# A change to a kernel

A Trainium2 kernel in raw Bass. Each change is traced through the code before it is run; then its result is given, and at the end why.

## The inputs

The reference program's inputs, by name, type and shape:

~~~text
L0_attn_x: float32 [4, 512, 256]
L0_attn_W_K: float32 [16, 128, 256]
L0_attn_W_Q: float32 [16, 128, 256]
L0_attn_W_V: float32 [16, 128, 256]
L0_attn_W_O: float32 [256, 2048]
L0_ffn_weight: float32 [256, 256]
L0_ffn_bias: float32 [256]
L1_attn_in_proj_w: float32 [256, 8512]
L1_attn_conv_w: float32 [4352, 4]
L1_attn_conv_b: float32 [4352]
L1_attn_dt_bias: float32 [64]
L1_attn_A_log: float32 [64]
L1_attn_D_param: float32 [64]
L1_attn_norm_w: float32 [4096]
L1_attn_out_proj_w: float32 [4096, 256]
L1_ffn_gate_w: float32 [704, 256]
L1_ffn_up_w: float32 [704, 256]
L1_ffn_down_w: float32 [256, 704]
L1_ffn_gate_s: float32 [704]
L1_ffn_up_s: float32 [704]
L1_ffn_down_s: float32 [256]
~~~

## The kernel

This version passes the check below. Parts that the changes do not touch are left out, as marked.

~~~python
from contextlib import ExitStack
import concourse.bass as bass
from concourse import mybir
F32 = mybir.dt.float32
BF16 = mybir.dt.bfloat16
F32R = mybir.dt.float32r
ALU = mybir.AluOpType
ACT = mybir.ActivationFunctionType
AX_X = mybir.AxisListType.X
P = 128
EPS = 1e-5
TAPS = 4
def two_layers(nc, x, wqkv, wo_t, w0, b0, w_pair, w_out, w_bc, w_dt, conv_par, dt_bias, a_log,
# ... lines 14 to 16 left out
    NT = S // P
    KT = D // P
    NPAIR = w_pair.shape[0]
# ... lines 20 to 25 left out
    W = NT * P
# ... lines 27 to 30 left out
    with ExitStack() as ctx:
        def sb(name, shape, dt=F32):
            return ctx.enter_context(nc.sbuf_tensor(name, shape, dt))
        def sem(name):
            return ctx.enter_context(nc.semaphore(name))
        bank = [ctx.enter_context(nc.psum_tensor(f"bank{i}", [P, 512], F32)) for i in range(8)]
        ident = sb("ident", [P, P])
        ident_bf = sb("ident_bf", [P, P], BF16)
        causal_bf = sb("causal_bf", [P, P], BF16)
        upto = sb("upto", [P, P])
        after = sb("after", [P, P])
# ... lines 42 to 83 left out
        mix = shared[:, 0:n_mix].rearrange("p (a h w) -> p a h w", a=2, h=2)
# ... lines 85 to 92 left out
        xs = place[:, 0:2 * W].rearrange("p (a w) -> p a w", a=2)
# ... lines 94 to 109 left out
        cb = sb("cb", [P, NT, P])
# ... lines 111 to 151 left out
        s_exp_done = sem("exp_done")
# ... lines 153 to 173 left out
        s_tap1 = sem("tap1")
        s_tap2 = sem("tap2")
        s_taps_done = sem("taps_done")
        s_conv_tanh = sem("conv_tanh")
        s_conv_silu = sem("conv_silu")
        s_b_turned = sem("b_turned")
        s_b_ev = sem("b_ev")
        s_cb_done = sem("cb_done")
        s_cb_ev = sem("cb_ev")
        s_dec_done = sem("dec_done")
        s_dec_ready = sem("dec_ready")
# ... lines 185 to 190 stand in the diff
        s_carried = sem("carried")
        s_x_turned = sem("x_turned")
        s_xdt_ready = sem("xdt_ready")
        s_xw_ready = sem("xw_ready")
        s_state_done = sem("state_done")
        s_state_ev = sem("state_ev")
        s_grow_ev = sem("grow_ev")
        s_off_done = sem("off_done")
        s_off_scaled = sem("off_scaled")
        s_base_done = sem("base_done")
        s_diag_done = sem("diag_done")
# ... lines 202 to 212 left out
        s_ffn_silu = sem("ffn_silu")
        s_ffn_hid = sem("ffn_hid")
        s_ffn_out = sem("ffn_out")
        s_res_ready = sem("res_ready")
        s_y_done = sem("y_done")
# ... lines 218 to 223 left out
        s_out_ready = sem("out_ready")
        s_q_hi = sem("q_hi")
        s_k_hi = sem("k_hi")
        s_v_hi = sem("v_hi")
        s_pt_a_hi = sem("pt_a_hi")
        s_pt_b_hi = sem("pt_b_hi")
        s_pt_c_hi = sem("pt_c_hi")
        s_cum_done = sem("cum_done")
        s_cum_ev = sem("cum_ev")
        s_cum_hi = sem("cum_hi")
        s_cum_split = sem("cum_split")
        s_cum_turned = sem("cum_turned")
# ... lines 236 to 243 stand in the diff
        s_w_in1 = sem("w_in1")
        s_out_in0 = sem("out_in0")
# ... lines 246 to 255 stand in the diff
            return bank[bk][:].rearrange("p (t a e) -> p a t e", t=NT // 2, a=2)
        block = ctx.enter_context(nc.Block())
        FFN_BANKS = ((3, 4), (5, 7))
        N_EARLY, N_LATE = 8, 9
        NCONST = 8
        @block.sync
        def _(sp):
            early = [
                (w0_sb[:], w0), (conv_sb[:], conv_par), (exp_a[:], a_log.unsqueeze(0).to_broadcast([P, MH])),
                (gs_sb[:], gate_s), (us_sb[:], up_s), (ds_bc[:], down_s.unsqueeze(0).to_broadcast([P, D])),
                (dw_sb[:, 0:FT - 1, :], down_t[0:(FT - 1) * P, :].rearrange("(f p) d -> p f d", p=P)),
                (dw_sb[0:FR, FT - 1, :], down_t[(FT - 1) * P:F, :]),
            ]
            late = [
                (b0_bc[:], b0.unsqueeze(0).to_broadcast([P, D])), (wo_sb[:], wo_t), (wbc_sb[:], w_bc), (wdt_sb[:], w_dt),
                (dtb_bc[:], dt_bias.unsqueeze(0).to_broadcast([P, MH])), (d_sb[:], d_col), (norm_sb[:], norm_col),
# ... lines 272 to 283 left out
            def out_load(b, n, par):
                sp.wait_ge(s_out_ready, b * NPAIR + n + 1)
                sp.dma_start(raw_out[:, par, :], w_out[bass.ds(n, 1), :, :].rearrange("h p d -> p (h d)")).then_inc(out_in[par], 16)
            def sequence(b, last):
# ... lines 288 to 302 left out
                sp.wait_ge(s_y_done, b + 2)
# ... lines 304 to 316 left out
        def _(pool):
            for free, n in POOL_CREDITS:
                pool.sem_inc(free, n)
            pool.memset(ident[:], 0.0).then_inc(s_consts, 1)
            pool.memset(upto[:], 1.0).then_inc(s_consts, 1)
            pool.memset(after[:], 1.0).then_inc(s_consts, 1)
            pool.memset(ones[:], 1.0).then_inc(s_consts, 1)
            pool.memset(causal_bf[:], 0.0).then_inc(s_consts, 1)
            pool.memset(minus_half[:], -0.5).then_inc(s_consts, 1)
            pool.memset(ident_bf[:], 0.0).then_inc(s_consts, 1)
            pool.wait_ge(s_consts, 7)
            for t in (ident, ident_bf):
                pool.affine_select(out=t[:], in_=t[:], compare_op=ALU.not_equal, fill=1.0, base=0,
                                   pattern=[[-1, P]], channel_multiplier=1)
            pool.affine_select(out=upto[:], in_=upto[:], compare_op=ALU.is_ge, fill=0.0, base=0,
                               pattern=[[1, P]], channel_multiplier=-1)
            pool.affine_select(out=after[:], in_=after[:], compare_op=ALU.is_ge, fill=0.0, base=-1,
                               pattern=[[-1, P]], channel_multiplier=1)
            pool.affine_select(out=causal_bf[:], in_=causal_bf[:], compare_op=ALU.is_ge, fill=-1e10, base=0,
                               pattern=[[-1, P]], channel_multiplier=1).then_inc(s_consts, 1)
            def rstd_of(g, t0, t1):
                pool.wait_ge(s_ln_var, g + 1)
                pool.tensor_tensor(rstd[:, t0:t1], var_eps[:, t0:t1], minus_half[:, t0:t1], ALU.pow).then_inc(s_ln_rstd, 1)
            def split_low(slot, par, width):
                pool.wait_ge(s_w_hi, slot + 1)
                pool.tensor_tensor(w_r_flat[par][1][:, 0:width], raw[:, par, 0:width],
# ... lines 343 to 349 stand in the diff
                                   dec[:, 0:NT - 1, bass.ds(n * 2, 2)].unsqueeze(3).to_broadcast([P, NT - 1, 2, HD]),
                                   ALU.mult).then_inc(s_xw_ready, 1)
            def carry_states(b, n):
                N = b * NPAIR + n
                pool.wait_ge(s_state_ev, N + 2)
                for c in range(1, NT - 1):
                    if c > 1:
                        pool.wait_ge(s_carried, N * 4 + c * 2 - 2)
                    pool.tensor_tensor(carry[:].rearrange("p (h q) -> p h q", h=2),
                                       state[:, c - 1, :].rearrange("p (h q) -> p h q", h=2),
                                       dec[:, NT - 2 + c, bass.ds(n * 2, 2)].unsqueeze(2).to_broadcast([P, 2, HD]),
                                       ALU.mult).then_inc(s_carried, 1)
                    pool.wait_ge(s_carried, N * 4 + c * 2 - 1)
                    pool.tensor_tensor(state[:, c, :], state[:, c, :], carry[:], ALU.add).then_inc(s_carried, 1)
            def pick_heads(b, n, par):
                pool.tensor_tensor(pick[:, par, :], ident[:, bass.ds(n * 2, 2)], ident[:, bass.ds(n * 2 + MH, 2)],
# ... lines 366 to 369 left out
            def add_squares(b, n):
                N = b * NPAIR + n
                pool.wait_ge(s_squared, N + 2)
                pool.wait_ge(s_summed, N + b + 1)
                pool.tensor_tensor(sumsq[:], sumsq[:], square, ALU.add).then_inc(s_summed, 1)
            def normalised(b, first=False):
                rstd_of(b * 3, 0, NT)
                if not first:
                    x_bias(b)
            def x_bias(b):
                pool.wait_ge(s_late, 16 * N_LATE)
                pool.wait_ge(s_ln_xn, b * 3 + 1)
                pool.tensor_tensor(x_sb[:], x_sb[:], b0_bc[:].unsqueeze(1).to_broadcast([P, NT, D]), ALU.add).then_inc(s_x_bias, 1)
# ... lines 383 to 386 left out
            def sequence(b, last):
                with pool.Fori(1, NH // 2) as i:
                    for par in range(2):
                        split_low(b * SLOTS + i * 2 + par, par, 3 * D)
                pool.wait_ge(s_ss_done, b + 1)
                rstd_of(b * 3 + 1, 0, NT - 1)
                pool.memset(sumsq[:], 0.0).then_inc(s_summed, 1)
                rstd_of(b * 3 + 2, NT - 1, NT)
                pick_heads(b, 0, 0)
                pick_heads(b, 1, 1)
                xn_low(b * 2 + 1)
                split_low(b * SLOTS + NH, 0, 2 * D)
# ... lines 399 to 405 stand in the diff
                        split_low(b * SLOTS + NH + n + 2, par, 2 * D)
                    elif not last:
# ... lines 408 to 425 stand in the diff
                pool.tensor_tensor(rms[:], ms_eps[:], minus_half[:], ALU.pow).then_inc(s_rms_ready, 1)
            normalised(0, first=True)
            xn_low(0)
            for h in range(2):
                split_low(h, h, 3 * D)
            x_bias(0)
            with pool.Fori(0, NB - 1) as b:
                sequence(b, False)
            sequence(NB - 1, True)
        @block.tensor
        def _(pe):
            for free, n in PE_CREDITS:
                pe.sem_inc(free, n)
            mm = pe.matmul
            def mm3(out, w, m, start, stop, **kw):
                for i, (a, b) in enumerate(((0, 1), (1, 0), (0, 0))):
                    ins = mm(out, lhsT=w(a), rhs=m(b), start=(start and i == 0), stop=(stop and i == 2), **kw)
                return ins
            pe.wait_ge(s_consts, NCONST)
            def turn_norm(g, tiles, banks):
                pe.wait_ge(s_ln_xn, g + 1)
                for d in range(KT):
                    for t in tiles:
                        ins = pe.transpose(bank[banks[d]][:, t * P:(t + 1) * P], xn[:, t, d * P:(d + 1) * P], ident[:])
# ... lines 450 to 472 left out
            def score(b, h, par):
# ... lines 474 to 476 left out
                pe.wait_ge(s_exp_done, N + 1)
                for q, bk, at in ((3, 2, 0), (2, 3, 0), (0, 3, 384), (1, 4, 0)):
                    w = (q + 1) * P
                    mm3(bank[bk][:, at:at + w], lambda i: q_r[:, i, q * P:(q + 1) * P], lambda i: k_r[:, i, 0:w], True, True)
                    mm(bank[bk][:, at + w - P:at + w], lhsT=ident_bf[:], rhs=causal_bf[:], start=False, stop=True,
                       skip_group_check=True).then_inc(s_scores_done, 1)
            def turn_probs(b, h, par):
                N = b * NH + h
                pe.wait_ge(s_norm_done, N + 1)
                pe.wait_ge(s_y_done, b + 1)
# ... lines 487 to 489 left out
                for q in range(NT):
                    ins = pe.transpose(bank[5][:, q * P:(q + 1) * P], prob[:, par, P_AT[q]:P_AT[q] + P], ident[:])
                ins.then_inc(s_turned_a, 1)
                pe.wait_ge(s_pt_b, N + 1)
                for k, q in ((1, 1), (1, 2), (1, 3), (3, 3)):
                    at = PT_AT[k] - PT_AT[1] + (q - k) * P
                    ins = pe.transpose(bank[6][:, at:at + P], prob[:, par, P_AT[q] + k * P:P_AT[q] + (k + 1) * P], ident[:])
                ins.then_inc(s_turned_b, 1)
                pe.wait_ge(s_z_ev, N + 1)
                for q in (2, 3):
                    ins = pe.transpose(bank[7][:, (q - 2) * P:(q - 1) * P], prob[:, par, P_AT[q] + 2 * P:P_AT[q] + 3 * P], ident[:])
                ins.then_inc(s_turned_c, 1)
            def weigh_values(b, h, par):
# ... lines 503 to 507 left out
                for k in range(NT):
                    ins = mm3(bank[7][:, k * P:W], lambda i: v_r[:, par, i, k, :], lambda i: prob_r[:, i, PT_AT[k]:PT_AT[k] + W - k * P],
                              k == 0, True, skip_group_check=True)
# ... lines 511 to 513 left out
            def out_heads(t, heads):
                for h in heads:
                    mm(bank[t][:, 0:D], lhsT=z_t[:, h, t * P:(t + 1) * P], rhs=wo_sb[:, h, :], start=(h == 0), stop=False)
            def attention_out(b):
                for t, first in ((2, 0), (0, NH - 2), (1, NH - 2), (3, 0)):
                    out_heads(t, range(first, NH - 2))
                    pe.wait_ge(s_z_ev, (b + 1) * NH + 1)
                    out_heads(t, range(NH - 2, NH))
                    for k in range(KT):
                        ins = mm(bank[t][:, 0:D], lhsT=xn_t[:, k, t * P:(t + 1) * P], rhs=w0_t[:, k, :],
                                 start=False, stop=(k == KT - 1))
                    ins.then_inc(s_attn_out, 1)
            def ffn_hidden(b, f):
                m = P if f < FT - 1 else FR
                pe.wait_ge(s_ffn_hid, b * FT + f + 1)
                for w, bk, done in ((gw_sb, FFN_BANKS[f % 2][0], s_ffn_gate), (uw_sb, FFN_BANKS[f % 2][1], s_ffn_up)):
                    for k in range(KT):
                        ins = mm(bank[bk][0:m, :], lhsT=w[:, k, f * P:f * P + m], rhs=xn_t[:, k, :], start=(k == 0), stop=(k == KT - 1))
                    ins.then_inc(done, 1)
            def ffn_down(b):
                pe.wait_ge(s_ffn_hid, (b + 1) * FT + 2)
                for t in range(NT):
                    for f in range(FT):
                        m = P if f < FT - 1 else FR
                        ins = mm(out_tile(FFN_BANKS[1], t), lhsT=f_hid[0:m, f, t * P:(t + 1) * P], rhs=dw_sb[0:m, f, :],
                                 start=(f == 0), stop=(f == FT - 1))
                ins.then_inc(s_ffn_out, 1)
            def mamba_start(b):
                for t in range(NT):
                    for k in range(KT):
                        ins = mm(bank[2][:, t * MH:(t + 1) * MH], lhsT=xn_t[:, k, t * P:(t + 1) * P], rhs=wdt_sb[:, k, :],
                                 start=(k == 0), stop=(k == KT - 1))
                ins.then_inc(s_dt_done, 1)
                for i in range(2):
                    for k in range(KT):
                        ins = mm(bank[i][:], lhsT=wbc_sb[:, k, i * P:(i + 1) * P], rhs=xn_t[:, k, :], start=(k == 0), stop=(k == KT - 1))
# ... lines 550 to 552 left out
                for i, (part, c) in enumerate([(after, c) for c in range(NT - 1)] + [(ones, c) for c in range(1, NT - 1)]):
                    ins = mm(bank[2][:, i * MH:(i + 1) * MH], lhsT=part[:], rhs=da[:, c, 0, :], start=True, stop=True)
                ins.then_inc(s_dec_done, 1)
                for t in range(NT):
                    ins = mm(bank[6][:, t * P:(t + 1) * P], lhsT=da[:, t, :, :].rearrange("p a h -> p (a h)"), rhs=upto[:],
# ... lines 558 to 560 left out
                pe.wait_ge(s_conv_silu, b * (NPAIR + 2) + 3)
                for t in range(NT):
                    ins = pe.transpose(bank[0][:, t * P:(t + 1) * P], b_t[:, t * P:(t + 1) * P], ident[:])
                ins.then_inc(s_b_turned, 1)
                for t in range(NT):
                    ins = mm(bank[1][:, t * P:(t + 1) * P], lhsT=b_t[:, t * P:(t + 1) * P], rhs=c_t[:, t * P:(t + 1) * P],
# ... lines 567 to 570 left out
                for t in range(NT):
                    ins = pe.transpose(bank[6][:, t * P:(t + 1) * P], cum[:, t * P:(t + 1) * P], ident[:])
                ins.then_inc(s_cum_turned, 1)
                ffn_hidden(b, 2)
                pe.wait_ge(s_xn_lo, (b * 2 + 2) * KT)
                pe.wait_ge(s_cb_ev, b + 1)
                project_x(b, 0, 0)
                ffn_hidden(b, 3)
                ffn_hidden(b, 4)
                ffn_hidden(b, 5)
                pe.wait_ge(s_b_ev, b + 1)
                project_gate(b, 0, 0)
                pe.wait_ge(s_dec_ready, b + 1)
                pe.wait_ge(s_cum_neg_ready, b + 1)
                pe.wait_ge(s_ffn_hid, b * FT + 7)
                spread_cum(b, 0, 0)
                ffn_down(b)
                mask_cum(b, 0)
            def project_x(b, n, par):
                N = b * NPAIR + n
                pe.wait_ge(s_w_ready, b * SLOTS + NH + n + 3)
                pe.wait_ge(s_taps_done, N + b * 2 + 2)
# ... lines 593 to 603 stand in the diff
                ins.then_inc(s_cum_spread, 1)
            def mask_cum(b, n):
                pe.wait_ge(s_grow_ev, b * NPAIR + n + 1)
                for h, done in ((0, s_cum0_done), (1, s_cum1_done)):
                    mm(bank[3 + h][:].rearrange("p (t i) -> p t i", t=NT), lhsT=causal_bf[:],
                       rhs=ident_bf[:].unsqueeze(1).to_broadcast([P, NT, P]), start=False, stop=True,
                       skip_group_check=True).then_inc(done, 1)
# ... lines 611 to 619 stand in the diff
                pe.wait_ge(s_xw_ready, N + 1)
                pe.wait_ge(s_off_scaled, N + 1)
                for c in range(NT - 1):
                    ins = mm(bank[2][:, c * P:(c + 1) * P], lhsT=b_sb[:, c, :], rhs=x_w[:, c, :], start=True, stop=True)
                ins.then_inc(s_state_done, 1)
            def off_block(b, n, par):
                N = b * NPAIR + n
                pe.wait_ge(s_carried, (N + 1) * 4)
                for c in range(1, NT):
                    ins = mm(bank[2][:, (c - 1) * P:c * P], lhsT=state[:, c - 1, :], rhs=c_t[:, c * P:(c + 1) * P], start=True, stop=True)
# ... lines 630 to 637 stand in the diff
                        ins = mm(bank[5][h * HD:(h + 1) * HD, c * P:(c + 1) * P], lhsT=x_dt[:, par, c, h * HD:(h + 1) * HD],
                                 rhs=mix[:, par, h, c * P:(c + 1) * P], start=True, stop=True)
                ins.then_inc(s_diag_done, 1)
            def project_out(b, n, par, first, last):
                N = b * NPAIR + n
                pe.wait_ge(s_hid_split, N + 2)
                pe.wait_ge(s_out_ready, N + 3)
                for t in range(NT):
                    ins = mm3(out_tile((6, 7), t), lambda i: hid_r[:, par, i, t * P:(t + 1) * P], lambda i: wo_r[:, par, i, :],
                              first and t % 2 == 0, last, skip_group_check=True)
                ins.then_inc(s_projected, 1)
            def first_qk(b):
                project_qk(b, 0, 0, lows=b * 2 * KT)
            def sequence(b, last):
                def head(h, par, more):
                    if more:
# ... lines 654 to 657 left out
                    if more:
                        score(b, h + 1, 1 - par)
                    weigh_values(b, h, par)
                    if more and par == 1:
# ... lines 662 to 672 left out
                out_heads(1, range(NH - 2))
                weigh_values(b, NH - 1, 1)
                attention_out(b)
                turn_norm(b * 3 + 1, range(NT - 1), (0, 1))
                turn_norm(b * 3 + 2, (NT - 1,), (0, 1)).then_inc(s_ln_turned, 1)
                pe.wait_ge(s_ln_xnt, b * 2 + 2)
                pe.wait_ge(s_xnt_half, b * 2 + 2)
                mamba_start(b)
                pe.wait_ge(s_res_ready, b + 1)
                if not last:
                    turn_norm(b * 3 + 3, range(NT), (6, 7)).then_inc(s_ln_turned, 1)
# ... lines 684 to 704 stand in the diff
                pair(1, 1, True, before=1)
                if not last:
                    pe.wait_ge(s_ln_xnt, b * 2 + 3)
                    pe.wait_ge(s_xnt_half, b * 2 + 3)
                pair(2, 0, True)
                pair(3, 1, True)
                with pe.Fori(2, NPAIR // 2 - 1) as i:
                    for par in range(2):
                        pair(i * 2 + par, par, True)
                pair(NPAIR - 2, 0, True)
                pair(NPAIR - 1, 1, False)
# ... lines 716 to 726 left out
                for t in range(NT):
                    ins = mm(bank[5][:, t:t + 1], lhsT=sumsq[:, t * P:(t + 1) * P], rhs=ones[:, 0:1], start=True, stop=True)
# ... lines 729 to 735 left out
            for o in range(KT):
                for k in range(KT):
                    ins = pe.transpose(bank[5][:, k * D + o * P:k * D + (o + 1) * P], w0_sb[:, o, k * P:(k + 1) * P], ident[:])
# ... lines 739 to 744 left out
        def _(act):
            for free, n in ACT_CREDITS:
                act.sem_inc(free, n)
            A = act.activation
            def copy_out(dst, src, done):
                A(dst, src, ACT.Copy).then_inc(done, 1)
            def high_out(dst, src, ready, count, done):
                act.wait_ge(ready, count)
                A(dst, src, ACT.Copy).then_inc(done, 1)
# ... lines 754 to 759 left out
            def w_high(slot, par, width):
                act.wait_ge(w_in[par], (slot - par + 2) * 8)
                A(w_r_flat[par][0][:, 0:width], raw[:, par, 0:width], ACT.Copy).then_inc(s_w_hi, 1)
            def exps(b, h, par):
                N = b * NH + h
                act.wait_ge(s_bias_done, N + 1)
                for q, bk, at in ((3, 2, 0), (2, 3, 0), (0, 3, 384), (1, 4, 0)):
                    w = (q + 1) * P
                    ins = A(prob[:, par, P_AT[q]:P_AT[q] + w], bank[bk][:, at:at + w], ACT.Exp,
                            bias=bias[:, par, q:q + 1], scale=SCALE, accum_out=total[:, par, q:q + 1])
                ins.then_inc(s_exp_done, 1)
# ... lines 771 to 776 left out
            def xn_high(k):
                act.wait_ge(s_ln_xnt, k + 1)
                act.wait_ge(s_xnt_half, k + 1)
                A(xn_r[:, 0, :, :], xn_t[:], ACT.Copy).then_inc(s_xn_hi, 1)
            def out_high(b, n, par):
                N = b * NPAIR + n
                act.wait_ge(out_in[par], (N - par + 2) * 8)
                act.wait_ge(s_projected, N + 1)
                A(wo_r[:, par, 0, :], raw_out[:, par, :], ACT.Copy, scale=norm_sb[:, bass.ds(n, 1)]).then_inc(s_out_hi, 1)
            def hid_high(b, n, par):
                N = b * NPAIR + n
                act.wait_ge(s_hid_ready, N + 2)
                act.wait_ge(s_projected, N + 1)
                A(hid_r[:, par, 0, :], hid, ACT.Copy).then_inc(s_hid_hi, 1)
            def squares(b, n):
# ... lines 792 to 794 left out
                A(square, hid, ACT.Square).then_inc(s_squared, 1)
            def gate_tanh(b, n, par):
                N = b * NPAIR + n
                act.wait_ge(s_w_used, b * NPAIR + n + 1)
                act.wait_ge(s_gate_ready, N + 1)
                A(gate_th[:], bank[0][:], ACT.Tanh, scale=0.5).then_inc(s_gate_tanh, 1)
            def tap_now(k, ch, src):
                act.wait_ge(s_conv_silu, k + 1)
                A(conv_acc[:], src, ACT.Identity, bias=conv_sb[:, ch, TAPS:TAPS + 1],
                  scale=conv_sb[:, ch, TAPS - 1:TAPS]).then_inc(s_tap0, 1)
            def conv_tanh(k):
                act.wait_ge(s_taps_done, k + 1)
                A(conv_th[:], conv_acc[:], ACT.Tanh).then_inc(s_conv_tanh, 1)
# ... lines 808 to 810 left out
            def ffn_tanh(b, f):
                m = P if f < FT - 1 else FR
                act.wait_ge(s_ffn_gate, b * FT + f + 1)
                act.wait_ge(s_ffn_silu, b * FT + f + 1)
                A(f_th[0:m, f % 2, :], bank[FFN_BANKS[f % 2][0]][0:m, :], ACT.Tanh, scale=gs_sb[0:m, f:f + 1]).then_inc(s_ffn_tanh, 1)
# ... lines 816 to 818 left out
            def sequence(b, last):
                def head(h, par, more, ahead):
                    if ahead and par == 1:
                        act.wait_ge(s_v_done, b * NH + h + 1)
                        w_high(b * SLOTS + h + 2, par, 3 * D)
                    if more:
# ... lines 825 to 828 left out
                    if ahead and par == 0:
                        act.wait_ge(s_v_done, b * NH + h + 2)
                        w_high(b * SLOTS + h + 2, par, 3 * D)
                    if more:
# ... lines 833 to 842 left out
                K = b * (NPAIR + 2)
                act.wait_ge(s_dt_absed, b + 1)
                A(dt_sb[:], dt_tmp[:], ACT.Exp, scale=-1.0).then_inc(s_dt_exp, 1)
                act.wait_ge(s_bc_done, b * 2 + 1)
                tap_now(K, NPAIR, bank[0][:])
                act.wait_ge(s_dt_exp, b + 1)
                A(dt_tmp[:], dt_sb[:], ACT.Ln, bias=1.0).then_inc(s_dt_ln, 1)
                conv_tanh(K)
                ffn_tanh(b, 0)
                act.wait_ge(s_bc_done, b * 2 + 2)
                tap_now(K + 1, NPAIR + 1, bank[1][:])
                xn_high(b * 2 + 1)
                conv_tanh(K + 1)
                act.wait_ge(s_dec_done, b + 1)
                A(dec[:].rearrange("p c h -> p (c h)"), bank[2][:, 0:(2 * NT - 3) * MH], ACT.Exp).then_inc(s_dec_ready, 1)
# ... lines 858 to 866 left out
                pair_conv_start(b, 0)
                conv_tanh(K + 2)
                ffn_tanh(b, 3)
                ffn_tanh(b, 4)
                ffn_tanh(b, 5)
                gate_tanh(b, 0, 0)
                def decays(n, par):
                    N = b * NPAIR + n
                    act.wait_ge(s_cum_spread, N + 1)
                    for h in range(2):
                        ins = A(grow[h * HD:(h + 1) * HD, par, 0:W - P], bank[3 + h][h * HD:(h + 1) * HD, P:W], ACT.Exp)
                    ins.then_inc(s_grow_ev, 1)
# ... lines 879 to 885 stand in the diff
                mixes(0, 0, 0)
                mixes(0, 0, 1)
                if not last:
                    xn_half(b * 2 + 2, 6)
                def pair(n, par, more, ahead, first=False):
                    N = b * NPAIR + n
                    if more:
                        pair_conv_start(b, n + 1)
                    if ahead:
                        act.wait_ge(s_w_used, N + 1)
                        w_high(b * SLOTS + NH + n + 2, par, 2 * D)
                    elif not last:
                        act.wait_ge(s_w_used, N + 1)
                        w_high((b + 1) * SLOTS + par, par, 3 * D)
# ... lines 900 to 925 stand in the diff
                    for par in range(2):
                        pair(i * 2 + par, par, True, True)
                pair(NPAIR - 2, 0, True, False)
                pair(NPAIR - 1, 1, False, False)
                if not last:
                    v_high(b + 1, 0, 0, 0)
                hid_high(b, NPAIR - 1, 1)
                squares(b, NPAIR - 1)
                if not last:
                    exps(b + 1, 0, 0)
# ... lines 936 to 943 left out
            A(exp_a[:], exp_a[:], ACT.Exp).then_inc(s_setup_act, 1)
# ... lines 945 to 949 left out
        def _(dve):
            for free, n in DVE_CREDITS:
                dve.sem_inc(free, n)
            stt = dve.scalar_tensor_tensor
            tt = dve.tensor_tensor
            ts = dve.tensor_scalar
            def low_of(dst, src, high, ready, count, done):
                dve.wait_ge(ready, count)
                tt(dst, src, high.bitcast(F32), ALU.subtract).then_inc(done, 1)
# ... lines 959 to 970 left out
            def ln_apply(g, src, tiles):
                dve.wait_ge(s_ln_rstd, g + 1)
                for t in tiles:
                    ins = ts(xn[:, t, :], src[:, t, :], meanvar[:, t, 0:1], rstd[:, t:t + 1], ALU.subtract, ALU.mult)
# ... lines 975 to 985 left out
            def probs_low(b, h):
                N = b * NH + h
                for lo, up, bk, ready, done in ((0, 512, 5, s_pt_a_hi, s_pt_a), (512, 1024, 6, s_pt_b_hi, s_pt_b), (1024, NP, 7, s_pt_c_hi, s_pt_c)):
                    low_of(prob_r[:, 1, lo:up], bank[bk][:, 0:up - lo], prob_r[:, 0, lo:up], ready, N + 1, done)
            def maxima(b, h, par):
# ... lines 991 to 997 left out
                ts(bias[:, par, :], neg_max[:, par, :], SCALE, None, ALU.mult).then_inc(s_bias_done, 1)
            def normalise(b, h, par):
                N = b * NH + h
                dve.wait_ge(s_exp_done, N + 2)
                dve.reciprocal(inv_total[:, par, :], total[:, par, :]).then_inc(s_inv_done, 1)
                dve.wait_ge(s_inv_done, N + 1)
                for q in range(NT):
                    pr = prob[:, par, P_AT[q]:P_AT[q] + (q + 1) * P]
                    ins = ts(pr, pr, inv_total[:, par, q:q + 1], None, ALU.mult)
                ins.then_inc(s_norm_done, 1)
            def pair_gate(b, n, par):
                N = b * NPAIR + n
                dve.wait_ge(s_gate_tanh, N + 1)
                stt(out=gate[:, par, :], in0=gate_th[:], scalar=1.0, in1=bank[0][:], op0=ALU.add, op1=ALU.mult).then_inc(s_gate_ready, 1)
            def conv_tap(k, ch, src, back):
                dve.wait_ge((s_tap0, s_tap1, s_tap2)[back - 1], k + 1)
                stt(out=conv_acc[:, back:W], in0=src[:, 0:W - back], scalar=conv_sb[:, ch, TAPS - 1 - back:TAPS - back],
                    in1=conv_acc[:, back:W], op0=ALU.mult, op1=ALU.add).then_inc((s_tap1, s_tap2, s_taps_done)[back - 1], 1)
            def conv_taps(k, ch, src):
                for back in range(1, TAPS):
                    conv_tap(k, ch, src, back)
            def conv_end(k, dst):
                dve.wait_ge(s_conv_tanh, k + 1)
                stt(out=dst, in0=conv_th[:], scalar=1.0, in1=conv_acc[:], op0=ALU.add, op1=ALU.mult).then_inc(s_conv_silu, 1)
            def ffn_hid(b, f):
# ... lines 1023 to 1026 left out
                dve.wait_ge(s_ffn_hid, N + 1)
                stt(out=f_silu[0:m, f % 2, :], in0=f_th[0:m, f % 2, :], scalar=1.0, in1=bank[o][0:m, :], op0=ALU.add, op1=ALU.mult).then_inc(s_ffn_silu, 1)
                dve.wait_ge(s_ffn_silu, N + 3)
                dve.wait_ge(s_ffn_up, N + 1)
                stt(out=f_hid[0:m, f, :], in0=bank[u][0:m, :], scalar=us_sb[0:m, f:f + 1], in1=f_silu[0:m, f % 2, :], op0=ALU.mult, op1=ALU.mult).then_inc(s_ffn_hid, 1)
# ... lines 1032 to 1037 left out
            def sequence(b, last):
                def head(h, par, more):
                    N = b * NH + h
                    if more:
# ... lines 1042 to 1045 left out
                    if more:
# ... lines 1047 to 1050 left out
                    if more:
# ... lines 1052 to 1062 left out
                for i, t in enumerate((2, 0, 1, 3)):
                    dve.wait_ge(s_attn_out, b * NT + i + 1)
                    tt(x2[:, t, :], bank[t][:, 0:D], x_sb[:, t, :], ALU.add).then_inc(s_x2_done, 1)
# ... lines 1066 to 1073 left out
                K = b * (NPAIR + 2)
                dve.wait_ge(s_dt_done, b + 1)
                tt(dt_raw[:], bank[2][:, 0:NT * MH].rearrange("p (t h) -> p t h", t=NT),
                   dtb_bc[:].unsqueeze(1).to_broadcast([P, NT, MH]), ALU.add).then_inc(s_dt_biased, 1)
                dve.wait_ge(s_dt_biased, b + 1)
                stt(out=wide(dt_tmp), in0=wide(dt_raw), scalar=-1.0, in1=wide(dt_raw), op0=ALU.mult, op1=ALU.max).then_inc(s_dt_absed, 1)
                conv_taps(K, NPAIR, bank[0])
                dve.wait_ge(s_dt_ln, b + 1)
                stt(out=wide(dt_sb), in0=wide(dt_raw), scalar=0.0, in1=wide(dt_tmp), op0=ALU.max, op1=ALU.add).then_inc(s_dt_ready, 1)
                dve.wait_ge(s_dt_ready, b + 1)
                for i in range(2):
                    ins = stt(out=da[:, :, i, :], in0=dt_sb[:], scalar=-1.0, in1=exp_a[:].unsqueeze(1).to_broadcast([P, NT, MH]),
                              op0=ALU.mult, op1=ALU.mult)
                ins.then_inc(s_da_ready, 1)
                conv_end(K, b_t[:])
                ffn_hid(b, 0)
                conv_taps(K + 1, NPAIR + 1, bank[1])
                conv_end(K + 1, c_t[:])
                dve.wait_ge(s_cum_hi, b + 1)
                dve.tensor_copy(cum, bank[6][:]).then_inc(s_cum_ev, 1)
                low_of(cum_r[MH:P, :], bank[6][MH:P, :], cum_r[MH:P, :], s_cum_hi, b + 1, s_cum_split)
                ffn_hid(b, 1)
                dve.wait_ge(s_cb_done, b + 1)
                dve.tensor_copy(cb[:].rearrange("p t i -> p (t i)"), bank[1][:]).then_inc(s_cb_ev, 1)
                dve.wait_ge(s_cum_turned, b + 1)
                ts(cum_neg[:], bank[6][:].rearrange("p (t h) -> p t h", t=NT)[:, :, 0:MH], -1.0, None, ALU.mult).then_inc(s_cum_neg_ready, 1)
                ffn_hid(b, 2)
                conv_taps(K + 2, 0, bank[1])
                conv_end(K + 2, xs[:, 0, :])
                for f in range(3, FT):
                    ffn_hid(b, f)
                pair_gate(b, 0, 0)
                if not last:
                    first_layernorm(b + 1)
                dve.wait_ge(s_ffn_out, b + 1)
                for i in range(2):
                    part = x2[:, 2 * i:2 * i + 2, :].rearrange("p t d -> p (t d)")
                    ins = tt(part, bank[FFN_BANKS[1][i]][:], part, ALU.add)
# ... lines 1112 to 1114 left out
                def out_low(n, par):
                    dve.wait_ge(s_out_hi, b * NPAIR + n + 1)
                    stt(out=wo_r[:, par, 1, :], in0=raw_out[:, par, :], scalar=norm_sb[:, bass.ds(n, 1)],
                        in1=wo_r[:, par, 0, :].bitcast(F32), op0=ALU.mult, op1=ALU.subtract).then_inc(s_out_ready, 1)
                def tail(n, par):
                    N = b * NPAIR + n
                    def base():
                        dve.wait_ge(s_diag_done, N + 1)
                        stt(out=y, in0=xs[:, par, :], scalar=d_sb[:, n:n + 1] if isinstance(n, int) else d_sb[:, bass.ds(n, 1)],
                            in1=bank[5][:], op0=ALU.mult, op1=ALU.add).then_inc(s_base_done, 1)
                    def off():
                        dve.wait_ge(s_off_done, N + 2)
                        dve.wait_ge(s_grow_ev, N + 1)
                        tt(y_in[:], bank[2][:, 0:W - P], grow[:, par, 0:W - P], ALU.mult).then_inc(s_off_scaled, 1)
                    def total_y():
                        dve.wait_ge(s_off_scaled, N + 2)
                        dve.wait_ge(s_base_done, N + 2)
                        tt(y[:, P:W], y[:, P:W], y_in[:], ALU.add).then_inc(s_y_ready, 1)
                    def gated():
                        dve.wait_ge(s_y_ready, N + 1)
                        dve.wait_ge(s_squared, N + 1)
                        dve.wait_ge(s_hid_split, N + 1)
# ... lines 1137 to 1143 stand in the diff
                    if not first:
# ... lines 1145 to 1180 stand in the diff
                    for par in range(2):
                        pair(i * 2 + par, par, True)
                pair(NPAIR - 2, 0, True)
                pair(NPAIR - 1, 1, False)
                out_low(NPAIR - 1, 1)
                if not last:
                    v_low(b + 1, 0, 0, 0)
                for step in tail(NPAIR - 1, 1):
                    step()
                if not last:
                    maxima(b + 1, 0, 0)
                dve.wait_ge(s_ss_done, b + 2)
                ts(ms_eps[:], bank[5][:, 0:NT], 1.0 / (NPAIR * P), 4 * EPS, ALU.mult, ALU.add).then_inc(s_ms_ready, 1)
# ... lines 1194 to 1198 left out
                for t in range(NT):
                    ins = stt(out=x2[:, t, :], in0=bank[6 + t // 2][:, (t % 2) * D:(t % 2 + 1) * D], scalar=rms[:, t:t + 1],
                              in1=x2[:, t, :], op0=ALU.mult, op1=ALU.add)
                ins.then_inc(s_y_done, 1)
# ... lines 1203 to 1211 left out
            ts(w0_sign[:], w0_sb[:], 0.0, 2.0, ALU.is_ge, ALU.mult).then_inc(s_setup_dve, 1)
            dve.wait_ge(s_setup_dve, 2)
            ts(w0_sign[:], w0_sign[:], -1.0, 1.0 / D, ALU.add, ALU.mult).then_inc(s_setup_sign, 1)
            dve.wait_ge(s_setup_sign, 1)
            for o in range(KT):
                ins = stt(out=w0_t[:, o, :], in0=w0_sign[:, o, :], scalar=w0_abs[:, o:o + 1], in1=w0_sb[:, o, :], op0=ALU.mult, op1=ALU.subtract)
            ins.then_inc(s_setup_sign, 1)
            dve.wait_ge(s_setup_sign, 2)
            tt(w0_sb[:], w0_t[:], w0_sb[:], ALU.add).then_inc(s_setup_dve, 1)
            dve.wait_ge(s_setup_pe, 1)
            dve.tensor_copy(w0_t[:].rearrange("p k d -> p (k d)"), bank[5][:]).then_inc(s_setup_dve, 1)
            ts(conv_sb[:], conv_sb[:], 0.5, None, ALU.mult)
            ts(gs_sb[:], gs_sb[:], 0.5, None, ALU.mult).then_inc(s_setup_dve, 1)
            dve.wait_ge(s_setup_dve, 5)
            tt(us_sb[:], us_sb[:], gs_sb[:], ALU.mult)
            tt(dw_sb[:, 0:FT - 1, :], dw_sb[:, 0:FT - 1, :], ds_bc[:].unsqueeze(1).to_broadcast([P, FT - 1, D]), ALU.mult)
            tt(dw_sb[0:FR, FT - 1, :], dw_sb[0:FR, FT - 1, :], ds_bc[0:FR, :], ALU.mult).then_inc(s_setup_dve, 1)
# ... lines 1229 to 1286 left out
~~~

## The check

Each version is built for the chip and then run in the instruction-level simulator with its race detector on. The run must end, and the outputs must be finite and agree with the reference within bounds. A version can fail by a data race, a semaphore race, a deadlock, NaN or inf, wrong values, a read of memory that it has not written, or a refusal by the build. The simulator fills memory that was never written with NaN and refuses most reads of bytes that still belong to an earlier tile.

## Change 1, to the kernel above

~~~diff
--- before.py
+++ after.py
@@ -185,6 +185,8 @@
         s_xc_done = sem("xc_done")
         s_gate_tanh = sem("gate_tanh")
         s_gate_ready = sem("gate_ready")
+        s_cum0_done = sem("cum0_done")
+        s_cum1_done = sem("cum1_done")
         s_mix_exp0 = sem("mix_exp0")
         s_mix_exp1 = sem("mix_exp1")
         s_mix_ready = sem("mix_ready")
@@ -236,8 +238,6 @@
         s_cum_neg_ready = sem("cum_neg_ready")
         s_pick_ready = sem("pick_ready")
         s_cum_spread = sem("cum_spread")
-        s_cum0_done = sem("cum0_done")
-        s_cum1_done = sem("cum1_done")
         s_hid_hi = sem("hid_hi")
         s_hid_split = sem("hid_split")
         s_w_in0 = sem("w_in0")
@@ -246,10 +246,11 @@
         s_out_in1 = sem("out_in1")
         w_in, out_in = (s_w_in0, s_w_in1), (s_out_in0, s_out_in1)
         PE_CREDITS = ((s_z_done, 1), (s_state_done, 1), (s_off_done, 1), (s_projected, 2), (s_ss_done, 1))
-        ACT_CREDITS = ((s_exp_done, 1), (s_state_ev, 1), (s_mix_exp1, 1))
+        ACT_CREDITS = ((s_exp_done, 1), (s_state_ev, 1))
         DVE_CREDITS = ((s_k_ev, 1), (s_v_ev, 1), (s_pt_a, 1), (s_pt_b, 1), (s_z_ev, 1), (s_x2_done, 1), (s_gate_ready, 1),
                        (s_conv_silu, 1), (s_off_scaled, 1), (s_base_done, 1), (s_hid_ready, 1),
-                       (s_ffn_silu, 2), (s_ffn_hid, 2), (s_y_done, 1), (s_out_ready, 2))
+                       (s_ffn_silu, 2), (s_ffn_hid, 2), (s_y_done, 1), (s_out_ready, 2), (s_mix_ready, 1),
+                       (s_xdt_ready, 1))
         POOL_CREDITS = ((s_hid_split, 1), (s_squared, 1), (s_w_ready, 2), (s_stored, 16))
         SLOTS = NH + NPAIR
         def v_half(bk):
@@ -343,7 +344,7 @@
                                    w_r_flat[par][0][:, 0:width].bitcast(F32), ALU.subtract).then_inc(s_w_ready, 1)
             def weigh_x(b, n, par):
                 N = b * NPAIR + n
-                pool.wait_ge(s_xdt_ready, N + 1)
+                pool.wait_ge(s_xdt_ready, N + 2)
                 pool.wait_ge(s_state_done, N + 1)
                 pool.tensor_tensor(x_w.rearrange("p c (h q) -> p c h q", h=2),
                                    x_dt[:, par, 0:NT - 1, :].rearrange("p c (h q) -> p c h q", h=2),
@@ -399,7 +400,7 @@
                 split_low(b * SLOTS + NH + 1, 1, 2 * D)
                 if not last:
                     normalised(b + 1)
-                def pair(n, par, ahead, first=False):
+                def pair(n, par, ahead, before=2):
                     weigh_x(b, n, par)
                     if ahead:
                         pick_heads(b, n + 2, par)
@@ -408,18 +409,20 @@
                         split_low((b + 1) * SLOTS + par, par, 3 * D)
                         if par == 0:
                             xn_low(b * 2 + 2)
+                    if before > 1:
+                        add_squares(b, n - 2)
                     carry_states(b, n)
-                    if not first:
+                    if before > 0:
                         hid_low(b, n - 1, 1 - par)
-                        add_squares(b, n - 1)
                 pool.wait_ge(s_dec_ready, b + 1)
-                pair(0, 0, True, first=True)
-                pair(1, 1, True)
+                pair(0, 0, True, before=0)
+                pair(1, 1, True, before=1)
                 with pool.Fori(1, NPAIR // 2 - 1) as i:
                     for par in range(2):
                         pair(i * 2 + par, par, True)
                 pair(NPAIR - 2, 0, False)
                 pair(NPAIR - 1, 1, False)
+                add_squares(b, NPAIR - 2)
                 hid_low(b, NPAIR - 1, 1)
                 add_squares(b, NPAIR - 1)
                 pool.wait_ge(s_ms_ready, b + 1)
@@ -593,11 +596,12 @@
                 project(bank[1][:], par, 1).then_inc(s_xc_done, 1)
             def project_gate(b, n, par):
                 pe.wait_ge(s_gate_ready, b * NPAIR + n + 1)
+                pe.wait_ge(s_xdt_ready, b * NPAIR + n + 1)
                 project(bank[0][:], par, 0).then_inc(s_w_used, 1)
             def spread_cum(b, n, par):
                 N = b * NPAIR + n
                 pe.wait_ge(s_pick_ready, N + 1)
-                pe.wait_ge(s_mix_exp1, N + 1)
+                pe.wait_ge(s_mix_ready, N + 1)
                 for h in range(2):
                     ins = mm(bank[3 + h][:], lhsT=pick[:, par, h:h + 1].to_broadcast([P, P]), rhs=cum_r[:],
                              start=True, stop=True)
@@ -611,9 +615,9 @@
             def turn_x(b, n, par):
                 N = b * NPAIR + n
                 pe.wait_ge(s_conv_silu, N + b * 2 + 4)
-                pe.wait_ge(s_mix_exp0, N + 1)
+                pe.wait_ge(s_gate_ready, N + 2)
                 for t in range(NT):
-                    ins = pe.transpose(bank[3][:, t * P:(t + 1) * P], xs[:, par, t * P:(t + 1) * P], ident[:])
+                    ins = pe.transpose(bank[0][:, t * P:(t + 1) * P], xs[:, par, t * P:(t + 1) * P], ident[:])
                 ins.then_inc(s_x_turned, 1)
             def make_states(b, n, par):
                 N = b * NPAIR + n
@@ -630,8 +634,8 @@
                 ins.then_inc(s_off_done, 1)
             def in_block(b, n, par):
                 N = b * NPAIR + n
-                pe.wait_ge(s_mix_ready, N + 1)
-                pe.wait_ge(s_xdt_ready, N + 1)
+                pe.wait_ge(s_mix_ready, N + 2)
+                pe.wait_ge(s_xdt_ready, N + 2)
                 pe.wait_ge(s_base_done, N + 1)
                 for c in range(NT):
                     for h in range(2):
@@ -684,21 +688,20 @@
                 def pair(n, par, more, before=2):
                     turn_x(b, n, par)
                     if not more and not last:
-                        pe.wait_ge(s_gate_ready, (b + 1) * NPAIR + 1)
+                        pe.wait_ge(s_xdt_ready, (b + 1) * NPAIR + 1)
                         pe.wait_ge(s_taps_done, (b + 1) * (NPAIR + 2))
                         first_qk(b + 1)
                     if more:
                         project_x(b, n + 1, 1 - par)
+                        project_gate(b, n + 1, 1 - par)
                     if before > 0:
                         off_block(b, n - 1, 1 - par)
                     if more:
-                        pe.wait_ge(s_xdt_ready, b * NPAIR + n + 1)
                         spread_cum(b, n + 1, 1 - par)
                     if before > 1:
                         project_out(b, n - 2, par, isinstance(n, int) and n == 2, False)
                     if more:
                         mask_cum(b, n + 1)
-                        project_gate(b, n + 1, 1 - par)
                     make_states(b, n, par)
                     in_block(b, n, par)
                 pair(0, 0, True, before=0)
@@ -879,7 +882,7 @@
                 def mixes(n, par, h):
                     act.wait_ge((s_cum0_done, s_cum1_done)[h], b * NPAIR + n + 1)
                     for c in range(NT):
-                        ins = A(mix[:, par, h, c * P:(c + 1) * P], bank[3 + h][:, c * P:(c + 1) * P], ACT.Exp,
+                        ins = A(bank[3 + h][:, c * P:(c + 1) * P], bank[3 + h][:, c * P:(c + 1) * P], ACT.Exp,
                                 bias=cum_neg[:, c, bass.ds(n * 2 + h, 1)])
                     ins.then_inc((s_mix_exp0, s_mix_exp1)[h], 1)
                 decays(0, 0)
@@ -900,26 +903,23 @@
                         if par == 1:
                             qk_high(b + 1, 0)
                     if more:
+                        gate_tanh(b, n + 1, 1 - par)
                         act.wait_ge(s_off_scaled, N + 1)
                         decays(n + 1, 1 - par)
                         if not ahead and not last:
                             act.wait_ge(s_w_used, N + 2)
                             xn_high(b * 2 + 2)
+                        conv_tanh(K + n + 3)
                         mixes(n + 1, 1 - par, 0)
-                    if not first:
-                        hid_high(b, n - 1, 1 - par)
-                    if more:
-                        conv_tanh(K + n + 3)
                     act.wait_ge(s_state_done, N + 2)
                     act.wait_ge(s_off_done, N + 1)
                     copy_out(state[:].rearrange("p c q -> p (c q)"), bank[2][:, 0:W - P], s_state_ev)
                     if more:
-                        gate_tanh(b, n + 1, 1 - par)
-                    out_high(b, n, par)
-                    if more:
                         mixes(n + 1, 1 - par, 1)
                     if not first:
+                        hid_high(b, n - 1, 1 - par)
                         squares(b, n - 1)
+                    out_high(b, n, par)
                 pair(0, 0, True, True, first=True)
                 pair(1, 1, True, True)
                 with act.Fori(1, NPAIR // 2 - 1) as i:
@@ -1137,7 +1137,7 @@
                         tt(hid, y, gate[:, par, :], ALU.mult).then_inc(s_hid_ready, 1)
                     return base, off, total_y, gated
                 def mixed(par, h):
-                    return tt(mix[:, par, h, :], mix[:, par, h, :], cb[:].rearrange("p t i -> p (t i)"), ALU.mult)
+                    return tt(mix[:, par, h, :], bank[3 + h][:], cb[:].rearrange("p t i -> p (t i)"), ALU.mult)
                 def pair(n, par, more, first=False):
                     N = b * NPAIR + n
                     ch = n + 1 if isinstance(n, int) else bass.ds(n + 1, 1)
@@ -1145,36 +1145,33 @@
                         base, off, total_y, gated = tail(n - 1, 1 - par)
                         dve.wait_ge(s_hid_ready, N)
                         base()
-                    dve.wait_ge(s_conv_silu, K + n + 4)
                     dve.wait_ge(s_x_turned, N + 1)
                     tt(x_dt[:, par, :, :].rearrange("p t (h q) -> p t h q", h=2),
-                       bank[3][:].rearrange("p (t h q) -> p t h q", t=NT, h=2),
+                       bank[0][:].rearrange("p (t h q) -> p t h q", t=NT, h=2),
                        dt_sb[:, :, bass.ds(n * 2, 2)].unsqueeze(3).to_broadcast([P, NT, 2, HD]), ALU.mult).then_inc(s_xdt_ready, 1)
                     dve.wait_ge(s_mix_exp0, N + 1)
                     mixed(par, 0)
-                    dve.wait_ge(s_mix_exp1, N + 2)
+                    dve.wait_ge(s_mix_exp1, N + 1)
                     mixed(par, 1).then_inc(s_mix_ready, 1)
+                    if more:
+                        conv_tap(K + n + 3, ch, bank[1], 1)
+                        conv_tap(K + n + 3, ch, bank[1], 2)
                     if not first:
                         off()
-                    if more:
-                        conv_tap(K + n + 3, ch, bank[1], 1)
-                    if not first:
-                        total_y()
-                    if more:
-                        conv_tap(K + n + 3, ch, bank[1], 2)
-                    if not first:
-                        gated()
                     if more:
                         conv_tap(K + n + 3, ch, bank[1], 3)
                     elif not last:
                         qk_low(b + 1, 0)
                     if not first:
-                        out_low(n - 1, 1 - par)
+                        total_y()
+                        gated()
                     if more:
                         conv_end(K + n + 3, xs[:, 1 - par, :])
                         if not first:
                             dve.wait_ge(s_hid_ready, N + 1)
                         pair_gate(b, n + 1, 1 - par)
+                    if not first:
+                        out_low(n - 1, 1 - par)
                 pair(0, 0, True, first=True)
                 pair(1, 1, True)
                 with dve.Fori(1, NPAIR // 2 - 1) as i:
~~~

### Trace

1. The hunks in order.
- s_cum0_done and s_cum1_done are declared earlier.
- Credits: s_mix_exp1 loses its 1; s_mix_ready and s_xdt_ready gain 1.
- weigh_x waits for s_xdt_ready at N+2.
- Pool pair: `before` replaces `first`; add_squares(n-2) runs ahead of carry_states; add_squares(NPAIR-2) follows the loop.
- project_gate gains a wait on s_xdt_ready, and spread_cum waits on s_mix_ready.
- turn_x writes bank 0 instead of bank 3 and waits on s_gate_ready at N+2.
- in_block's thresholds move to N+2.
- PE pair: project_gate follows project_x; the first_qk guard becomes s_xdt_ready.
- mixes writes its exponentials back into banks 3 and 4.
- ACT pair is reordered: gate_tanh early; hid_high, squares and out_high late.
- mixed reads banks 3 and 4; its s_mix_exp1 wait becomes N+1.
- DVE pair drops a s_conv_silu wait, x_dt reads bank 0, and the taps, tail and out_low are reordered.

2. Credits. s_mix_ready after mixed(n) stands at N+2. `pe.wait_ge(s_mix_ready, N + 1)` in spread_cum(0) passes on the credit; in spread_cum(n+1) it asks for N+2, so mixed(n) is complete. in_block(n) asks for N+2, which is mixed(n). s_xdt_ready after x_dt(n) is likewise N+2: weigh_x and in_block agree. mixed waits for s_mix_exp1 at N+1 without a credit, which is mixes(n,1) exactly. With b=1, N=NPAIR, the counts continue unbroken.

3. Bank 0. Does turn_x(n) overwrite a gate projection still being read? pair_gate(n) brings s_gate_ready to N+2, which turn_x awaits, and pair_gate itself waited for gate_tanh(n). Does project_gate(n+1) overwrite the turned x? It waits for s_xdt_ready at N+2, after x_dt(n) has read bank 0. In the last pair, `pe.wait_ge(s_xdt_ready, (b + 1) * NPAIR + 1)` means every x_dt of the sequence; the taps_done wait beside it covers bank 1. The handoffs are closed both ways.

4. Banks 3 and 4. spread_cum(n+1) writes them after mixed(n) has read both, since the increment sits on the second mixed and VectorE is FIFO by the Trainium skill's page on PSUM. decays reads before mask_cum, which waits on s_grow_ev. mixes(h) starts after cum_h_done, and mixed(h) after mix_exp_h. PE may write bank 4 while ACT works on bank 3: different banks. The in-place ACTIVATE has an fp32 output in PSUM, which the same page permits. mixed has one PSUM input and one from cb, within VectorE's limit of one; so has x_dt. spread_cum uses start=True, so mask_cum still accumulates on matmul data, and ACT's writes change no has_written bits before the next start.

5. The mix buffer is first written by DVE instead of ACT. Is in_block(n-2) finished with mix[par]? mask_cum(n) is in PE pair n-1, after in_block(n-2); cum_done leads to mix_exp and then mixed. In addition base(n-1) waits for diag_done of n-1. For n=0 the same chain runs through the earlier mask_cum. Both halves are written in full before in_block reads. Banks 3 and 4 at the next attention: in_block(last) has waited for all mixed work on the same PE queue.

6. Removed `dve.wait_ge(s_conv_silu, K + n + 4)`. With K=b(NPAIR+2), K+n+4 equals N+2b+4, turn_x's own wait. x_turned therefore implies it, and base(n) one pair later has its xs ordered.

7. Does the new order lock? For a middle n, PE runs turn_x(n), project_x(n+1), project_gate(n+1), off_block(n-1), spread_cum(n+1), project_out(n-2), mask_cum(n+1), make_states(n), in_block(n). project_gate needs x_dt(n): DVE needs only diag_done(n-1), hid_ready and x_turned. spread_cum needs mixed(n), whose mixes ran in ACT pair n-1; mixes(n,1) there follows the state copy, which needs make_states(n-1), already issued. project_out(n-2) needs hid_split N and out_ready N+1: hid_high(n-2) at the end of ACT pair n-1, hid_low(n-2) at the end of Pool pair n-1, out_low(n-2) at the end of DVE pair n-1. None of those needs PE pair n.

8. ACT pair n: gate_tanh(n+1) needs project_gate. off_scaled N+1 needs off(n-1), which follows taps 1 and 2 on DVE; those need tap_now, first in the ACT pair. conv_tanh needs tap 3, right after off. hid_high(n-1) needs gated(n-1), which needs squares(n-2) and hid_low(n-2) from pair n-1. out_high(n) needs s_projected N+1: credit 2 plus n-1 projections in the first sequence, through project_out(n-2). No cycle appears.

9. Pool. For n=2, add_squares(0) waits for s_squared 2: credit plus squares(0), at the end of ACT pair 1. s_summed is then the memset alone, 1. At the end NPAIR-2 and NPAIR-1 are added, so each index is added once. squares' opening lines are left out; nothing printed shows a lost guard on square. In pair NPAIR-2, xn_low waits for xn_high, reached after decays; weigh_x precedes it, so make_states is not held back.

10. Last pair: qk_low now stands before total_y and gated. It needs qk_high, which needs first_qk, which needs x_dt(last), already issued by DVE. The first slot's low weights and xn_low come in Pool pair NPAIR-2. qk_high precedes hid_high on ACT and does not wait for gated, so this is satisfiable. The views of y, hid, square and x_w are defined in left-out lines; no verdict rests on them.

11. Other reuse. pair_gate(n+1) waits for hid_ready N+1, so gated(n-1) has read gate[1-par]. decays(n+1) waits for off(n-1) before rewriting grow. x_dt(n) follows diag_done(n-1), thus make_states(n-2) and weigh_x(n-2) are over. The earlier s_w_used still follows project_x on PE.

12. Weighing. No printed line gives a fault. The riskiest access is bank 0 shared by the gate projection and the turned x; `pe.wait_ge(s_xdt_ready, b * NPAIR + n + 1)` and turn_x's s_gate_ready wait close it. The residual doubt is aliasing in left-out lines. The forecast is a pass.

Verdict before the run: it passes the check (chance of passing: 84 in 100).

### Result

The version passed the check. It also gave the right result on a Trainium2 chip.

## Why change 1 passed

A near version produced NaN or inf:

~~~text
NonfiniteError: dt.float32@bank3_set:[[512, 128], [1, 128]]_acted has 2067 nonfinite elements, 12.615966796875%
~~~

From that version to this one (the hunks that bear on the fault; one other is left out):

~~~diff
--- before.py
+++ after.py
@@ -587,4 +589,5 @@
                 spread_cum(b, 0, 0)
                 ffn_down(b)
+                mask_cum(b, 0)
             def project_x(b, n, par):
                 N = b * NPAIR + n
@@ -604,4 +607,10 @@
                              start=True, stop=True)
                 ins.then_inc(s_cum_spread, 1)
+            def mask_cum(b, n):
+                pe.wait_ge(s_grow_ev, b * NPAIR + n + 1)
+                for h, done in ((0, s_cum0_done), (1, s_cum1_done)):
+                    mm(bank[3 + h][:].rearrange("p (t i) -> p t i", t=NT), lhsT=causal_bf[:],
+                       rhs=ident_bf[:].unsqueeze(1).to_broadcast([P, NT, P]), start=False, stop=True,
+                       skip_group_check=True).then_inc(done, 1)
             def turn_x(b, n, par):
                 N = b * NPAIR + n
@@ -692,4 +701,6 @@
                     if before > 1:
                         project_out(b, n - 2, par, isinstance(n, int) and n == 2, False)
+                    if more:
+                        mask_cum(b, n + 1)
                     make_states(b, n, par)
                     in_block(b, n, par)
@@ -870,5 +881,5 @@
                     ins.then_inc(s_grow_ev, 1)
                 def mixes(n, par, h):
-                    act.wait_ge(s_grow_ev, b * NPAIR + n + 1)
+                    act.wait_ge((s_cum0_done, s_cum1_done)[h], b * NPAIR + n + 1)
                     for c in range(NT):
                         ins = A(bank[3 + h][:, c * P:(c + 1) * P], bank[3 + h][:, c * P:(c + 1) * P], ACT.Exp,
@@ -1084,6 +1095,5 @@
                 ffn_hid(b, 1)
                 dve.wait_ge(s_cb_done, b + 1)
-                tt(cb[:], bank[1][:].rearrange("p (t i) -> p t i", t=NT), upto[:].unsqueeze(1).to_broadcast([P, NT, P]),
-                   ALU.mult).then_inc(s_cb_ev, 1)
+                dve.tensor_copy(cb[:].rearrange("p t i -> p (t i)"), bank[1][:]).then_inc(s_cb_ev, 1)
                 dve.wait_ge(s_cum_turned, b + 1)
                 ts(cum_neg[:], bank[6][:].rearrange("p (t h) -> p t h", t=NT)[:, :, 0:MH], -1.0, None, ALU.mult).then_inc(s_cum_neg_ready, 1)
@@ -1128,6 +1138,5 @@
                     return base, off, total_y, gated
                 def mixed(par, h):
-                    return stt(out=mix[:, par, h, :], in0=bank[3 + h][:], scalar=1.0, in1=cb[:].rearrange("p t i -> p (t i)"),
-                               op0=ALU.min, op1=ALU.mult)
+                    return tt(mix[:, par, h, :], bank[3 + h][:], cb[:].rearrange("p t i -> p (t i)"), ALU.mult)
                 def pair(n, par, more, first=False):
                     N = b * NPAIR + n
~~~

The place to break numerically is the exponential that now stays in PSUM: `mixes` writes `bank[3 + h]` in place and `mixed` multiplies it by `cb`, which is copied from bank 1 without a mask. Above the causal limit the exponent is a positive decay difference and may overflow. `mask_cum` adds `causal_bf`, -1e10 where the source position exceeds the target, before `act.wait_ge((s_cum0_done, s_cum1_done)[h], b * NPAIR + n + 1)` lets the Exp run, so those entries become 0.

The near version has no `mask_cum`. Its `mixes` waits on `s_grow_ev` and takes Exp of the unmasked sums; `op0=ALU.min` and the product with `cb`, which `upto` had already masked, repair the result only afterwards, in `mixed`. The message names a bank 3 output, 128 partitions by 128 columns, written by an activation: one trip of `mixes(.., 0)`. Of 16384 elements 2067 is 12.616 per cent. The checker stopped there, before the min. On a chip, min and a zero in `cb` would likely have removed it; not run.

The deciding rule, that a nonfinite result of an activation fails, comes from the message and the stated check. Ordering holds by `pe.wait_ge(s_mix_ready, N + 1)`, by `turn_x`'s wait on `s_gate_ready`, and by `project_gate`'s wait on `s_xdt_ready`.

The trace in hindsight. Steps 3 and 4 decided it: bank 0 handed over both ways, and banks 3 and 4 ordered from `spread_cum` through `mask_cum`, `mixes` and `mixed`. Step 4 had "mixes(h) starts after cum_h_done" but never asked what the mask does to the size of the exponent, the very thing the near version lost.

Step 1 is false in "in_block's thresholds move to N+2": two of three do, and `s_base_done` stays at N+1. The other counts recompute. Step 8's "tap_now, first in the ACT pair" rests on `pair_conv_start`, whose body is left out; steps 9 and 10 leave the guard on `square` and the buffer views open. The pass settles these for the simulator, and the chip run gave the right result.

To carry over. When a change leaves an exponential in place in PSUM, check, besides the bank's handoffs, that the mask is added before the Exp and not after, since here the checker refused nonfinite values that a later min and a zero in `cb` were there to remove.
